# A change to a kernel

A Trainium2 kernel in raw Bass. Each change is traced through the code before it is run; then its result is given, and at the end why.

## The inputs

From the reference program:

~~~python
kernel_name = 'mk_hybrid_d1_jaxref_r8_e5d653'
~~~

The reference program's inputs, by name, type and shape:

~~~text
L0_attn_a_x: float32 [4, 1024, 128]
L0_attn_a_qkv_w: float32 [384, 128]
L0_attn_a_qkv_b: float32 [384]
L0_attn_a_out_w: float32 [128, 128]
L0_attn_a_out_b: float32 [128]
L0_attn_b_Wq_down: float32 [128, 1024]
L0_attn_b_Wk_down: float32 [128, 1024]
L0_attn_b_Wv_down: float32 [128, 1024]
L0_attn_b_Wq_up_c: float32 [64, 4]
L0_attn_b_Wq_up_e: float32 [64, 4]
L0_attn_b_Wk_up_c: float32 [64, 4]
L0_attn_b_Wk_up_e: float32 [64, 4]
L0_attn_b_Wv_up: float32 [64, 8]
L0_attn_b_Wc: float32 [128, 128]
L0_ffn_W_exp: float32 [128, 512]
L0_ffn_b_exp: float32 [512]
L0_ffn_up_weights: float32 [9, 256, 2, 2]
L0_ffn_up_bias: float32 [512]
L0_ffn_down_weights: float32 [9, 256, 2, 2]
L0_ffn_W_con: float32 [512, 128]
L0_ffn_b_con: float32 [128]
L0_ffn_down_bias: float32 [128]
~~~

## The kernel

This version passes the check below. Parts that the changes do not touch are left out, as marked.

~~~python
from contextlib import ExitStack
import numpy as np
import concourse.bass as bass
from concourse import mybir
P = 128
B = 4
T = 1024
D = 128
H = 16
DH = D // H
HG = 4
G = H // HG
KT = T // P
CH = 512
CT = CH // P
NC = T // CH
HID = 512
HC = HID // P
STAGES = 9
LAT = 64
VW = DH + 1
SPLIT = 3
R_SPLIT = SPLIT * SPLIT * DH
R_BIAS = 3 * KT
R_MAX = R_SPLIT + R_BIAS
R_ALL = R_MAX + SPLIT
LEAD = 16
ROWS_LAG = 6
SIDES = 3
EPS = 1e-5
SCALE = float(np.float32(1.0) / np.sqrt(np.float32(DH)))
BIG = 1e30
F32 = mybir.dt.float32
BF16 = mybir.dt.bfloat16
ALU = mybir.AluOpType
ACT = mybir.ActivationFunctionType
AX_X = mybir.AxisListType.X
def attention_plan(causal):
    steps, pieces = [], []
    for qc in range(NC):
        for kb in range(KT):
            lo = max(0, kb * P - qc * CH) if causal else 0
            if lo < CH:
                steps.append((qc, kb, lo))
    for h in range(HG):
        for qt in range(KT):
            for half in range(NC):
                width = min(CH, (qt + 1) * P - half * CH) if causal else CH
                if width > 0:
                    at = qt * P - half * CH
                    pieces.append((h, qt, half, width, at if 0 <= at < width else None))
    return steps, pieces
def build(nc, x, out, wqkv, bqk, bv, wout_a, bout, ident, identb, alibi_q, alibi_k, dist, mask,
          down_t, up, sign, cos, sin, wout_b, w_exp, b_exp, up_w, up_bias, down_w, w_con_t, b_con,
          down_bias):
    ctx = ExitStack()
    with ctx:
        def sb(name, shape, dt=F32):
            return ctx.enter_context(nc.sbuf_tensor(name, shape, dt))
        def sem(name):
            return ctx.enter_context(nc.semaphore(name))
        def sems(name, n):
            return [sem(f"{name}{i}") for i in range(n)]
        def dram(name, shape, dt):
            return nc.dram_tensor(name, shape, dt, kind="Internal").ap()
        X = sb("X", [P, B * KT, D])
        O = sb("O", [P, B * KT, D])
        V = sb("V", [P, B, KT, H * VW])
        QA = sb("QA", [R_ALL, G, HG, T], BF16)
        KA = sb("KA", [R_ALL, G, HG, T], BF16)
        VR = sb("VR", [P, G, KT, HG * VW])
        DIST = sb("DIST", [P, H, P], BF16)
        MASK = sb("MASK", [P, 2, P], BF16)
        IDB = sb("IDB", [P, P], BF16)
        ID = sb("ID", [P, P])
        MX = sb("MX", [P, 2, HG * KT, NC])
        NM = sb("NM", [P, 3, HG * KT])
        MP = sb("MP", [P, 2, SPLIT, HG * KT], BF16)
        MT = sb("MT", [SPLIT * HG * KT, G, P], BF16)
        OT = sb("OT", [P, NC, CH])
        RD = sb("RD", [P, 2, CT * HG])
        WQKV = sb("WQKV", [P, 3, D])
        BQK = sb("BQK", [P, 2])
        BV = sb("BV", [P, D])
        WOUT = sb("WOUT", [P, 2, D])
        BOUT = sb("BOUT", [P, D])
        WB = sb("WB", [P, 5, D])
        UP = sb("UP", [P, 5, DH])
        SIGN = sb("SIGN", [P, DH])
        BD = sb("BD", [P, 5, 2, DH])
        COS = sb("COS", [P, T])
        SIN = sb("SIN", [P, T])
        WUP = sb("WUP", [P, HID])
        BUP = sb("BUP", [P, HC])
        UPB = sb("UPB", [P, HC])
        WDNT = sb("WDNT", [P, HID])
        WDN = sb("WDN", [P, HC, D])
        BEFF = sb("BEFF", [1, HID])
        FB = sb("FB", [P, 2, D])
        HALF = sb("HALF", [P, CT])
        CHAIN = 10 * CH
        WORK = sb("WORK", [P, 2 * CHAIN])
        ROT = WDNT
        SPL = sb("SPL", [P, 2, 2, SPLIT, CH], BF16)
        STATS = sb("STATS", [P, 2, CT, 6])
        MV = sb("MV", [P, 2, CT, 2])
        VE = sb("VE", [P, 2, CT])
        RS = sb("RS", [P, 2, CT])
        def work(j, at, n=1):
            return WORK[:, j * CHAIN + at * CH:j * CHAIN + (at + n) * CH]
        xn = [work(j, 0) for j in range(2)]
        xt = [work(j, 1) for j in range(2)]
        os_ = [work(j, 2) for j in range(2)]
        ott = [work(j, 3) for j in range(2)]
        gel = [work(j, 4, HC) for j in range(2)]
        q32 = [(work(j, 8), os_[j]) for j in range(2)]
        rest = [(work(j, 9), ott[j]) for j in range(2)]
        PR = WORK[:, 0:4 * 2 * CH].rearrange("p (s h q) -> p s h q", s=4, h=2)
        DOWN = O[:, 0:3 * 8, :].rearrange("p (k j) c -> p k j c", k=3)
        at = 8 * CH
        WST = WORK[:, at:at + 4 * CH].rearrange("p (b w) -> p b w", b=2)
        TMP = WORK[:, at + 4 * CH:at + 6 * CH].rearrange("p (b w) -> p b w", b=4)
        YW = WORK[:, at + 6 * CH:at + 8 * CH].rearrange("p (b w) -> p b w", b=2)
        YB = WORK[:, at + 8 * CH:at + 10 * CH].rearrange("p (b w) -> p b w", b=2)
        YC = WORK[:, at + 10 * CH:at + 12 * CH].rearrange("p (b w) -> p b w", b=2)
        PS = ctx.enter_context(nc.psum_tensor("PS", [P, 8, CH], F32))
        SM_BANK, OT_BANK = 4, 7
        qs = [dram(f"qs{i}", [B, SPLIT, DH, H, T], BF16) for i in range(2)]
        ks = [dram(f"ks{i}", [B, SPLIT, DH, H, T], BF16) for i in range(2)]
        x_in = sem("x_in")
        consts_in = sem("consts_in")
        bias_rows_in = sem("bias_rows_in")
        phase = sem("phase")
        setup = sem("setup")
        apart = sem("apart")
        fold = sem("fold")
        folded_pe = sem("folded_pe")
        bfly_in = sems("bfly_in", 2)
        bfly = sem("bfly")
        out_sem = sem("out_sem")
        block = ctx.enter_context(nc.Block())
        ENGINES = 5
        X_LOADS = B + 4
        def wait_apart(e, s, value):
            e.wait_ge(s, value)
            e.sem_inc(apart, 1)
        def end_phase(e, n):
            e.drain().then_inc(phase, 1)
            e.wait_ge(phase, ENGINES * n)
        class Chunks:
            def __init__(self, name, layer, attended, ffn, project):
                self.layer, self.attended, self.ffn, self.project = layer, attended, ffn, project
                self.norms = 2 if ffn and project is not None else 1
                self.turns = self.norms + attended
                self.first_wide = HC if ffn else 0
                self.projections = (0 if project is None else (2 if project == 0 else 4))
                self.wides = self.first_wide + self.projections
                self.split = 3 if project == 0 else 4
                self.lag = 2 if ffn else 1
                self.last_xt = [gel[j][:, 0:CH] if ffn else xt[j] for j in range(2)]
                def two(signal, used=True):
                    return sems(f"{name}_{signal}", 2) if used else None
                self.o_copied = two("o_copied", attended)
                self.x_biased = two("x_biased", attended and layer == 0)
                self.ffn_biased = two("ffn_biased", ffn)
                self.x_added = two("x_added", attended)
                self.stats_done = two("stats_done")
                self.mv_done = two("mv_done")
                self.var_ready = two("var_ready")
                self.rstd_ready = two("rstd_ready")
                self.xn_ready = two("xn_ready")
                self.turn_full = two("turn_full")
                self.turn_free = two("turn_free")
                self.y_full = two("y_full", attended)
                self.y_used = two("y_used", attended)
                self.d_full = two("d_full", ffn)
                self.d_used = two("d_used", ffn)
                self.v_full = two("v_full", project is not None)
                self.v_used = two("v_used", project is not None)
                self.wide_full = two("wide_full")
                self.gelu_done = two("gelu_done", ffn)
                self.proj_used = two("proj_used", project is not None)
                self.split_step = two("split_step", project is not None)
                self.parts_done = two("parts_done", project is not None)
                self.stored = two("stored", project is not None)
        CA = Chunks("pa", 0, 0, 0, 0)
        CB = Chunks("pb", 0, 1, 1, 1)
        CC = Chunks("pc", 1, 1, 1, None)
        def slots(e, c, slot):
            def at(it, k, lag):
                if isinstance(it, int):
                    n = NC * it + k - lag
                    return divmod(n, NC) if 0 <= n < NC * B else None
                back, j = divmod(k - lag, NC)
                return (it + back if back else it), j
            def batch(it):
                for k in range(NC):
                    where = (at(it, k, 0), at(it, k, 1) if c.ffn else None,
                             at(it, k, c.lag) if c.project is not None else None)
                    if any(w is not None for w in where):
                        slot(*where)
            batch(0)
            with e.Fori(1, B) as it:
                batch(it)
            batch(B)
        def bank(j, i):
            return PS[:, 4 * j + i, :]
        def tile0(it, j):
            return it * KT + j * CT
        def blocks(it, j, n=CT, first=0):
            at = tile0(it, j) + first
            return slice(at, at + n) if isinstance(it, int) else bass.ds(at, n)
        def block_of(it):
            return slice(it, it + 1) if isinstance(it, int) else bass.ds(it, 1)
        def chunks_pe(pe, c):
            def turn(it, j, i, src):
                pe.wait_ge(c.turn_free[j], it * c.turns + (i + 1))
                for t in range(CT):
                    mm = pe.transpose(bank(j, 0)[:, t * P:(t + 1) * P], src[:, t * P:(t + 1) * P], ID[:, :])
                mm.then_inc(c.turn_full[j], 1)
            def normed(it, j, k):
                pe.wait_ge(c.xn_ready[j], it * c.norms + (k + 1))
                turn(it, j, c.attended + k, xn[j])
            def wide(it, j, n, lhs, rhs):
                m, own = (n - 2, 1) if n >= 2 else (n - 2 + c.wides, 0)
                if m < c.first_wide:
                    pe.wait_ge(c.gelu_done[j], it * HC + (own * HC + m + 1))
                else:
                    pe.wait_ge(c.proj_used[j], it * c.projections
                               + (own * c.projections + m - c.first_wide + 1))
                pe.matmul(bank(j, 2 + n % 2), lhs, rhs, start=True, stop=True).then_inc(c.wide_full[j], 1)
            def rows(it, j, src, weights, full):
                for t in range(CT):
                    mm = pe.matmul(bank(j, 1)[:, t * P:(t + 1) * P], src[:, t * P:(t + 1) * P], weights,
                                   start=True, stop=True)
                mm.then_inc(full[j], 1)
            weights, VALUES = (WQKV, 2) if c.project == 0 else (WB, 4)
            def do(part, step, *more):
                if part:
                    step(*part, *more)
            def attended(it, j):
                pe.wait_ge(c.o_copied[j], it + 1)
                turn(it, j, 0, os_[j])
            def out_projection(it, j):
                pe.wait_ge(c.turn_free[j], it * c.turns + 2)
                pe.wait_ge(c.d_used[j], it + 1)
                rows(it, j, ott[j], WOUT[:, c.layer, :], c.y_full)
            def expand(it, j, n):
                if n == 0:
                    pe.wait_ge(c.turn_free[j], it * c.turns + (c.attended + 2))
                wide(it, j, n, WUP[:, n * P:(n + 1) * P], xt[j])
            def contract(it, j, tiles):
                if tiles[0] == 0:
                    if c.v_used is not None:
                        pe.wait_ge(c.v_used[j], it + 1)
                    pe.wait_ge(c.y_used[j], it + 2)
                    pe.wait_ge(c.gelu_done[j], it * HC + 2 * HC)
                for t in tiles:
                    for n in range(HC):
                        mm = pe.matmul(bank(j, 1)[:, t * P:(t + 1) * P],
                                       gel[j][:, n * CH + t * P:n * CH + (t + 1) * P],
                                       WDN[:, n, :], start=(n == 0), stop=(n == HC - 1))
                if tiles[-1] == CT - 1:
                    mm.then_inc(c.d_full[j], 1)
            def project(it, j, k):
                if k == 0:
                    pe.wait_ge(c.turn_free[j], it * c.turns + (c.turns + 1))
                wide(it, j, c.first_wide + k, weights[:, k, :], c.last_xt[j])
            def values(it, j):
                pe.wait_ge(c.v_used[j], it + 1)
                if c.ffn:
                    pe.wait_ge(c.d_used[j], it + 2)
                    if isinstance(it, int) and it == B - 1:
                        pe.wait_ge(c.y_used[j], it + 2)
                    else:
                        pe.wait_ge(c.y_used[j], it + 3)
                rows(it, j, c.last_xt[j], weights[:, VALUES, :], c.v_full)
            def slot(first, second, third):
                if c.project == 0:
                    do(third, project, 0)
                    do(third, project, 1)
                    do(third, values)
                    do(first, normed, 0)
                elif c.project == 1:
                    do(second, expand, 0)
                    do(second, expand, 1)
                    do(second, expand, 2)
                    do(third, normed, 1)
                    do(second, expand, 3)
                    do(first, attended)
                    do(third, project, 0)
                    do(first, out_projection)
                    do(third, project, 1)
                    do(second, contract, range(CT))
                    do(third, project, 2)
                    do(third, project, 3)
                    do(first, normed, 0)
                    do(third, values)
                else:
                    do(second, expand, 0)
                    do(first, attended)
                    do(second, expand, 1)
                    do(second, expand, 2)
                    do(first, out_projection)
                    do(second, expand, 3)
                    do(second, contract, range(CT - 1))
                    do(first, normed, 0)
                    do(second, contract, range(CT - 1, CT))
            for j in range(2):
                for s in (c.y_full, c.d_full, c.v_full):
                    if s is not None:
                        pe.sem_inc(s[j], 1)
            slots(pe, c, slot)
        def chunks_act(act, c):
            def turn(it, j, i, dst, readers):
                act.wait_ge(c.turn_full[j], it * c.turns + (i + 1))
                if readers is not None:
                    act.wait_ge(readers[j], it + 1)
                if c.ffn and c.project is not None and i == 0 and (not isinstance(it, int) or it):
                    act.wait_ge(c.stored[j], it * 32 - 31)
                nc.scalar.copy(dst, bank(j, 0)).then_inc(c.turn_free[j], 1)
            def gelu(it, j, n):
                act.wait_ge(c.wide_full[j], it * c.wides + (n + 1))
                if n == 0:
                    act.wait_ge(c.d_full[j], it + 1)
                    if c.v_full is not None:
                        act.wait_ge(c.v_full[j], it + 1)
                nc.scalar.activation(gel[j][:, n * CH:(n + 1) * CH], bank(j, 2 + n % 2), ACT.Gelu,
                                     bias=BUP[:, n:n + 1]).then_inc(c.gelu_done[j], 1)
            def values(it, j):
                act.wait_ge(c.v_full[j], it + 2)
                nc.scalar.copy(values_of(it, j), bank(j, 1).rearrange("p (t h d) -> p t h d", t=CT, h=H))\
                    .then_inc(c.v_used[j], 1)
            def slot(first, second, third):
                if c.project == 0:
                    if first:
                        turn(*first, 0, xt[first[1]], c.v_full)
                    return
                if second:
                    gelu(*second, 0)
                    if c.project == 1:
                        gelu(*second, 1)
                        gelu(*second, 2)
                if third:
                    turn(*third, 2, c.last_xt[third[1]], None)
                if second and c.project == 1:
                    gelu(*second, 3)
                if first:
                    turn(*first, 0, ott[first[1]], c.y_full)
                if second and c.project is None:
                    for n in range(1, HC):
                        gelu(*second, n)
                if first:
                    turn(*first, 1, xt[first[1]], None)
                if third:
                    values(*third)
            for j in range(2):
                act.sem_inc(c.turn_free[j], 1)
                if c.ffn:
                    act.sem_inc(c.gelu_done[j], HC)
            slots(act, c, slot)
        def values_of(it, j):
            return V[:, block_of(it), j * CT:(j + 1) * CT, :]\
                .rearrange("p a t (h w) -> p (a t) h w", h=H)[:, :, :, 0:DH]
        def chunks_pool(pool, c):
            def power(it, j, k):
                pool.wait_ge(c.var_ready[j], it * c.norms + (k + 1))
                nc.gpsimd.tensor_tensor(RS[:, j, :], VE[:, j, :], HALF[:, :], ALU.pow).then_inc(c.rstd_ready[j], 1)
            def bias(it, j, row, sem_):
                xs = X[:, blocks(it, j), :]
                nc.gpsimd.tensor_tensor(xs, xs, row.unsqueeze(1).broadcast_to([P, CT, D]),
                                        ALU.add).then_inc(sem_[j], 1)
            def last_part(it, j, qk):
                pool.wait_ge(c.split_step[j], it * 2 * c.split + (qk + 1) * c.split)
                nc.gpsimd.tensor_tensor(SPL[:, j, qk, 2, :], rest[j][qk], SPL[:, j, qk, 1, :],
                                        ALU.subtract).then_inc(c.parts_done[j], 1)
            def slot(first, second, third):
                if first and c.attended:
                    it, j = first
                    if not isinstance(it, int) or it:
                        wait_apart(pool, c.turn_free[j], it * c.turns - (c.turns - 2))
                        if c.project is not None:
                            wait_apart(pool, c.stored[j], it * 32 - 31)
                    nc.gpsimd.tensor_copy(os_[j].rearrange("p (t d) -> p t d", t=CT),
                                          O[:, blocks(it, j), :]).then_inc(c.o_copied[j], 1)
                    if c.layer == 0:
                        bias(it, j, BOUT[:, :], c.x_biased)
                if first:
                    power(*first, 0)
                if third:
                    last_part(*third, 0)
                if first and c.ffn:
                    it, j = first
                    wait_apart(pool, c.xn_ready[j], it * c.norms + 1)
                    bias(it, j, FB[:, 0, :], c.ffn_biased)
                if second and c.norms == 2:
                    power(*second, 1)
                if third:
                    last_part(*third, 1)
            slots(pool, c, slot)
        def chunks_dve(dve, c):
            adds = c.attended + c.ffn
            def add(it, j, k, full, used, biased):
                dve.wait_ge(full[j], it + 2)
                if biased is not None:
                    dve.wait_ge(biased[j], it + 1)
                xs = X[:, blocks(it, j), :]
                nc.vector.tensor_tensor(xs, bank(j, 1).rearrange("p (t d) -> p t d", t=CT), xs,
                                        ALU.add).then_inc(c.x_added[j], 1)
                dve.wait_ge(c.x_added[j], it * adds + (k + 1))
                dve.sem_inc(used[j], 1)
            def row_of(it, j, t):
                return X[:, blocks(it, j, 1, t), :].rearrange("p a d -> p (a d)")
            def stats(it, j, k):
                for t in range(CT):
                    s = nc.vector.bn_stats(STATS[:, j, t, :], row_of(it, j, t))
                s.then_inc(c.stats_done[j], 1)
                wait_apart(dve, c.stats_done[j], it * c.norms + (k + 1))
                for t in range(CT):
                    s = nc.vector.bn_aggr(MV[:, j, t, :], STATS[:, j, t, :])
                s.then_inc(c.mv_done[j], 1)
                dve.wait_ge(c.mv_done[j], it * c.norms + (k + 1))
                nc.vector.tensor_scalar(VE[:, j, :], MV[:, j, :, 1], EPS, None, ALU.add).then_inc(c.var_ready[j], 1)
            def norm(it, j, k):
                dve.wait_ge(c.rstd_ready[j], it * c.norms + (k + 1))
                dve.wait_ge(c.turn_free[j], it * c.turns + (c.attended + k + 1 if k else 1))
                for t in range(CT):
                    s = nc.vector.tensor_scalar(xn[j][:, t * P:(t + 1) * P], row_of(it, j, t),
                                                MV[:, j, t, 0:1], RS[:, j, t:t + 1], ALU.subtract, ALU.mult)
                s.then_inc(c.xn_ready[j], 1)
            def project(it, j, qk):
                scale = SCALE if qk == 0 else 1.0
                q, r = q32[j][qk], rest[j][qk]
                if qk == 0:
                    dve.wait_ge(c.stored[j], it * 32 + 1)
                if c.project == 0:
                    n = c.first_wide + qk
                    dve.wait_ge(c.wide_full[j], it * c.wides + (n + 1))
                    nc.vector.tensor_scalar(q, bank(j, 2 + n % 2), BQK[:, qk:qk + 1], scale,
                                            ALU.add, ALU.mult).then_inc(c.proj_used[j], 1)
                else:
                    cols = slice(j * CH, (j + 1) * CH)
                    for i, (dst, table) in enumerate(((r, COS), (ROT[:, :], SIN))):
                        n = c.first_wide + 2 * qk + i
                        dve.wait_ge(c.wide_full[j], it * c.wides + (n + 1))
                        nc.vector.scalar_tensor_tensor(out=dst, in0=bank(j, 2 + n % 2), scalar=scale,
                                                       in1=table[:, cols], op0=ALU.mult,
                                                       op1=ALU.mult).then_inc(c.proj_used[j], 1)
                    dve.wait_ge(c.proj_used[j], it * c.projections + (c.projections + 2 * qk + 2))
                    nc.vector.tensor_tensor(q, r, ROT[:, :], ALU.add).then_inc(c.split_step[j], 1)
            def split(it, j, qk):
                q, r, step = q32[j][qk], rest[j][qk], it * 2 * c.split + (qk + 1) * c.split
                if c.project == 0:
                    dve.wait_ge(c.proj_used[j], it * c.projections + (c.projections + qk + 1))
                else:
                    dve.wait_ge(c.split_step[j], step - 3)
                nc.vector.tensor_copy(SPL[:, j, qk, 0, :], q).then_inc(c.split_step[j], 1)
                dve.wait_ge(c.split_step[j], step - 2)
                nc.vector.tensor_tensor(r, q, SPL[:, j, qk, 0, :], ALU.subtract).then_inc(c.split_step[j], 1)
                dve.wait_ge(c.split_step[j], step - 1)
                nc.vector.tensor_copy(SPL[:, j, qk, 1, :], r).then_inc(c.split_step[j], 1)
            def values(it, j):
                dve.wait_ge(c.v_full[j], it + 2)
                nc.vector.tensor_tensor(values_of(it, j), bank(j, 1).rearrange("p (t h d) -> p t h d", t=CT, h=H),
                                        BV[:, :].rearrange("p (h d) -> p h d", h=H).unsqueeze(1)
                                        .broadcast_to([P, CT, H, DH]), ALU.add).then_inc(c.v_used[j], 1)
            def slot(first, second, third):
                if third:
                    project(*third, 0)
                if first:
                    if c.attended:
                        add(*first, 0, c.y_full, c.y_used, c.x_biased if c.layer == 0 else None)
                    stats(*first, 0)
                if third:
                    split(*third, 0)
                if first:
                    norm(*first, 0)
                if second:
                    add(*second, 1, c.d_full, c.d_used, c.ffn_biased)
                    if c.norms == 2:
                        stats(*second, 1)
                if third:
                    project(*third, 1)
                if second and c.norms == 2:
                    norm(*second, 1)
                if third:
                    split(*third, 1)
                    if c.project == 0:
                        values(*third)
            for j in range(2):
                for s in (c.y_used, c.d_used, c.v_used):
                    if s is not None:
                        dve.sem_inc(s[j], 1)
                if c.project is not None:
                    dve.sem_inc(c.proj_used[j], c.projections)
            slots(dve, c, slot)
        def chunks_sp(sp, c):
            def slot(first, second, third):
                if c.project is None and second:
                    it, j = second
                    sp.wait_ge(c.x_added[j], it * 2 + 2)
                    sp.dma_start(out[block_of(it), j * CH:(j + 1) * CH, :]
                                 .rearrange("a (t p) d -> p (a t) d", p=P),
                                 X[:, blocks(it, j), :]).then_inc(out_sem, 16)
                if third:
                    it, j = third
                    for qk, scratch in enumerate((qs[c.project], ks[c.project])):
                        sp.wait_ge(c.parts_done[j], it * 2 + (qk + 1))
                        sp.dma_start(scratch[block_of(it), :, :, :, j * CH:(j + 1) * CH]
                                     .rearrange("a s d h t -> (d h) (a s) t"),
                                     SPL[:, j, qk, :, :]).then_inc(c.stored[j], 16)
            if c.project is not None:
                for j in range(2):
                    sp.sem_inc(c.stored[j], 1)
            slots(sp, c, slot)
            for j in range(2):
                if c.project is not None:
                    sp.wait_ge(c.stored[j], 32 * B + 1)
            if c.project is None:
                sp.wait_ge(out_sem, 16 * NC * B)
        class Attention:
            def __init__(self, layer):
                self.layer = layer
                self.steps, self.pieces = attention_plan(layer == 1)
                self.ns = len(self.steps)
                self.quota = self.shares()
                n = "ab"[layer]
                self.loaded = sems(f"{n}_loaded", G)
                self.maxed = sems(f"{n}_maxed", G)
                self.values = sem(f"{n}_values")
                self.st_full = sem(f"{n}_st_full")
                self.exp_done = sem(f"{n}_exp_done")
                self.pv_done = sem(f"{n}_pv_done")
                self.ot_free = sem(f"{n}_ot_free")
                self.ot_turned = sem(f"{n}_ot_turned")
                self.sm_full = sem(f"{n}_sm_full")
                self.sm_free = sem(f"{n}_sm_free")
# ... lines 538 to 543 left out
                self.total = len(self.steady)
                self.final = [y for y in self.steady if y[2][0] == "out" or y[2][1] < G]
                steady = [k % SIDES for k in range(self.total)]
                before = steady[-self.base:]
# ... lines 548 to 550 left out
            def distances(self, history, slots):
                whole = history + slots
                result = []
                for k in range(len(history), len(whole)):
                    d = next((d for d in range(1, k + 1) if whole[k - d] == whole[k]), None)
                    result.append((whole[k], d))
                return result
            def shares(self):
                n = len(self.pieces)
                cost = [self.pieces[(i + LEAD) % n][3] + 64 for i in range(n)]
                weight = [(CH - lo) * 2 + (256 if 0 <= kb * P - qc * CH < CH else 0) + 64
                          for qc, kb, lo in self.steps]
                quota, i, spent, done = [], 0, 0, 0
                for w in weight:
                    done += w
                    first = i
                    while i < n and spent + cost[i] / 2 < sum(cost) * done / sum(weight):
                        spent += cost[i]
                        i += 1
# ... lines 570 to 572 left out
            def items(self, g, s):
# ... lines 574 to 576 left out
                for p in range(first, first + self.quota[s]):
                    items.append(("piece", p // n + 1, p % n))
                    if p % n == ROWS_LAG - 1:
                        items.append(("rows", p // n))
                half = next(i for i, (qc, _, _) in enumerate(self.steps) if qc == 1)
                if s == half + 3:
                    items.append(("out", g, 0))
                if g and s == 2:
                    items.append(("out", g - 1, 1))
                if g == G - 1 and s == self.ns - 1:
                    items.append(("out", g, 1))
                return items
            def side(self, it, last, g, s):
                items, slots = (self.final, self.slots_final) if last else (self.steady, self.slots_steady)
                return [(it * self.total + (self.base + k), slots[k][0], slots[k][1], x)
                        for k, (gg, ss, x) in enumerate(items) if (gg, ss) == (g, s)]
        AA, AB = Attention(0), Attention(1)
        def batches(e, body):
            with e.Fori(0, B - 1) as it:
                body(it, False)
            body(B - 1, True)
        def unit_of(it, g):
            return (it, g) if g < G else (it + 1, g - G)
        def attention_pe(pe, a):
            ns = a.ns
            def scores(it, g, s, pair, m):
                b, g = unit_of(it, g)
                qc, kb, lo = a.steps[s]
                if s == 0 and pair == 0:
                    pe.wait_ge(a.maxed[g], (b + 1) * 48)
                if m is not None:
                    pe.wait_ge(a.exp_done, m)
                for hh in range(2):
# ... lines 610 to 612 left out
                    mm = pe.matmul(PS[:, 2 * pair + hh, lo:CH], KA[:, g, h, kb * P:(kb + 1) * P],
                                   QA[:, g, h, qc * CH + lo:(qc + 1) * CH], start=True, stop=not has)
                    if has:
                        block = DIST[:, g * HG + h, :] if a.layer == 0 else MASK[:, 0, :]
# ... lines 617 to 619 left out
            def weighted(it, g, s):
                qc, kb, lo = a.steps[s]
                t = it * (G * ns) + (g * ns + s)
                if s == 0:
# ... lines 624 to 626 left out
                pe.wait_ge(a.exp_done, t * 2 + 2)
                last = s + 1 == ns or a.steps[s + 1][0] != qc
                for h in range(HG):
                    mm = pe.matmul(PS[32 * h:32 * h + VW, OT_BANK, lo:CH],
# ... lines 631 to 634 left out
            def side(n, slot, back, item, it=0):
                kind = item[0]
                if back is not None:
                    pe.wait_ge(a.sm_free, n - (back - 1))
                bank_ = PS[:, SM_BANK + slot, :]
                if kind == "piece":
# ... lines 641 to 644 left out
                    mm = pe.matmul(bank_[:, 0:width], QA[0:R_MAX, g, h, qt * P:(qt + 1) * P],
                                   KA[0:R_MAX, g, h, half * CH:half * CH + width],
                                   start=True, stop=diagonal is None)
                    if diagonal is not None:
                        block = DIST[:, g * HG + h, :] if a.layer == 0 else MASK[:, 1, :]
                        mm = pe.matmul(bank_[:, diagonal:diagonal + P], IDB[:, :], block, start=False, stop=True)
# ... lines 651 to 654 left out
                else:
                    o = NC * item[1] + item[2]
                    pe.wait_ge(a.ot_free, it * (G * NC) + (o + 2))
                    for t in range(CT):
                        mm = pe.transpose(bank_[:, t * P:(t + 1) * P], OT[:, item[2], t * P:(t + 1) * P], ID[:, :])
                mm.then_inc(a.sm_full, 1)
# ... lines 661 to 665 left out
            def body(it, last):
                for g in range(G):
                    for s in range(ns):
# ... lines 669 to 672 left out
                        for pair in range(2):
                            if not (last and following[0] == G):
                                scores(it, following[0], following[1], pair, t * 2 + (pair + 1))
                            for x in todo[cuts[pair]:cuts[pair + 1]]:
# ... lines 677 to 681 left out
        def attention_act(act, a):
            ns = a.ns
            def exps(it, g, s, pair, first=False):
                lo = a.steps[s][2]
                t = it * (G * ns) + (g * ns + s)
                act.wait_ge(a.st_full, t * 2 + (pair + 1))
                if not first:
                    act.wait_ge(a.pv_done, t)
                nc.scalar.activation(PR[:, 2 * ((g * ns + s) % 2) + pair, :, lo:CH],
                                     PS[:, 2 * pair:2 * pair + 2, lo:CH], ACT.Exp).then_inc(a.exp_done, 1)
# ... lines 692 to 694 left out
            def body(it, last):
                for g in range(G):
                    for s in range(ns):
                        qc = a.steps[s][0]
                        for pair in range(2):
                            f = (g, s + 1) if s + 1 < ns else (g + 1, 0)
                            if not (last and f[0] == G):
                                exps(it, f[0], f[1], pair)
                        if s + 1 == ns or a.steps[s + 1][0] != qc:
                            t = it * (G * ns) + (g * ns + s)
                            act.wait_ge(a.pv_done, t + 2)
                            act.wait_ge(a.ot_turned, it * (G * NC) + (NC * g + qc + 1))
                            nc.scalar.copy(OT[:, qc, :], PS[:, OT_BANK, :]).then_inc(a.ot_free, 1)
            batches(act, body)
        def attention_dve(dve, a):
            RCHAIN = 5
# ... lines 711 to 723 left out
            def side(it, n, slot, item):
# ... lines 725 to 739 left out
                else:
                    g, qc = item[1], item[2]
                    o = NC * g + qc
                    rows = bank_.rearrange("p (t h r) -> p t h r", t=CT, h=HG)
                    rd = RD[:, qc, :].rearrange("p (t h) -> p t h", t=CT)
                    nc.vector.reciprocal(rd, rows[:, :, :, DH]).then_inc(a.ot_turned, 1)
                    dve.wait_ge(a.ot_turned, it * (G * NC) + (o + 3))
                    dst = O[:, bass.ds(it * KT + qc * CT, CT), g * HG * DH:(g + 1) * HG * DH]
                    nc.vector.tensor_tensor(dst.rearrange("p t (h d) -> p t h d", h=HG), rows[:, :, :, 0:DH],
                                            rd.unsqueeze(3).broadcast_to([P, CT, HG, DH]),
                                            ALU.mult).then_inc(a.sm_free, 1)
            dve.sem_inc(a.ot_turned, 2)
            for n, item in enumerate(a.before):
                side(0, n, a.slots_before[n][0], item)
            def body(it, last):
                for g in range(G):
                    for s in range(ns):
                        for n, slot, _, item in a.side(it, last, g, s):
                            side(it, n, slot, item)
            ns = a.ns
            batches(dve, body)
        def attention_pool(pool, a, extra):
            def values(b, g):
                nc.gpsimd.tensor_copy(VR[:, g, :, :].unsqueeze(1),
                                      V[:, bass.ds(b, 1), :, g * HG * VW:(g + 1) * HG * VW]).then_inc(a.values, 1)
            for g in range(G):
                values(0, g)
            extra(pool)
            with pool.Fori(0, B - 1) as it:
                for g in range(G):
                    wait_apart(pool, a.pv_done, it * (G * a.ns) + ((g + 1) * a.ns + 1))
                    values(it + 1, g)
        def attention_sp(sp, a):
            def load(b, g):
                heads = slice(g * HG, (g + 1) * HG)
                for i in range(SPLIT):
                    for j in range(SPLIT):
                        r = (SPLIT * i + j) * DH
                        sp.dma_start(QA[r:r + DH, g, :, :].rearrange("d h t -> d (h t)"),
                                     qs[a.layer][bass.ds(b, 1), i, :, heads, :].rearrange("a d h t -> (a d) (h t)"))\
                            .then_inc(a.loaded[g], 16)
                    r = SPLIT * i * DH
                    sp.dma_start(KA[r:r + SPLIT * DH, g, :, :].rearrange("d h t -> d (h t)"),
                                 ks[a.layer][bass.ds(b, 1), :, :, heads, :].rearrange("a s d h t -> (a s d) (h t)"))\
                        .then_inc(a.loaded[g], 16)
            def maxima(g, n):
                sp.wait_ge(a.sm_free, n + 1)
                for i in range(SPLIT):
                    sp.dma_start(QA[R_MAX + i:R_MAX + i + 1, g, :, :].rearrange("a h (q t) -> a (h q) t", t=P),
                                 MT[i * HG * KT:(i + 1) * HG * KT, g, :]).then_inc(a.maxed[g], 16)
# ... lines 790 to 792 left out
            def body(it, last):
                for g in range(G):
                    for s in range(a.ns):
                        for n, _, _, item in a.side(it, last, g, s):
                            if item[0] == "rows":
                                maxima(item[1] % G, n)
                    if not last:
                        sp.wait_ge(a.exp_done, it * (2 * G * a.ns) + 2 * (g + 1) * a.ns)
                        load(it + 1, g)
            batches(sp, body)
        def butterflies(pool):
            done = [0]
            def settle():
                pool.wait_ge(bfly, done[0])
            def op(dst, a, b, f):
                nc.gpsimd.tensor_tensor(dst, a, b, f).then_inc(bfly, 1)
                done[0] += 1
            def stage(stage, tensors, w, crossed):
# ... lines 811 to 824 left out
            def load(n):
                src = up_w[n:n + 1, :] if n < STAGES else down_w[2 * STAGES - 1 - n:2 * STAGES - n, :]
                pool.dma_start(WST[:, n % 2, :], src.broadcast_to([P, 4 * HID // 2])).then_inc(bfly_in[n % 2], 16)
# ... lines 828 to 843 left out
        def _(sp):
# ... lines 845 to 874 left out
            chunks_sp(sp, CC)
        @block.gpsimd
        def _(pool):
            nc.gpsimd.memset(HALF[:, :], -0.5).then_inc(fold, 1)
            nc.gpsimd.memset(V[:, :, :, :].rearrange("p b k (h w) -> p (b k h) w", w=VW)[:, :, DH:VW], 1.0)
            nc.gpsimd.memset(MX[:, :, :, :], -3.0e38)
            nc.gpsimd.memset(BD[:, :, :, :], 0.0).then_inc(fold, 1)
            pool.wait_ge(fold, 2)
            chunks_pool(pool, CA)
            end_phase(pool, 1)
            def extra(pool):
                nc.gpsimd.tensor_tensor(FB[:, 0, :], FB[:, 0, :], FB[:, 1, :], ALU.add)
                pool.dma_start(YW[:, 0, :], w_exp).then_inc(consts_in, 16)
                pool.dma_start(YB[0:1, 0, :], b_exp).then_inc(consts_in, 16)
                pool.dma_start(YC[:, 0, :], w_con_t).then_inc(consts_in, 16)
                pool.wait_ge(consts_in, 48)
                butterflies(pool)
            attention_pool(pool, AA, extra)
            end_phase(pool, 2)
            nc.gpsimd.memset(MX[:, :, :, :], -3.0e38)
            end_phase(pool, 3)
            chunks_pool(pool, CB)
# ... lines 897 to 901 left out
        def _(act):
            chunks_act(act, CA)
            act.wait_ge(folded_pe, 1)
            nc.scalar.copy(WB[:, 0:4, :], PS[:, 0, :].rearrange("p (k d) -> p k d", k=4))
            nc.scalar.copy(WB[:, 4, :], PS[:, 1, 0:P])
            end_phase(act, 1)
            attention_act(act, AA)
            end_phase(act, 2)
            act.wait_ge(folded_pe, 2)
            nc.scalar.copy(WDN[:, :, :], PS[:, 0, :].rearrange("p (n d) -> p n d", n=HC))
            end_phase(act, 3)
            chunks_act(act, CB)
# ... lines 914 to 943 left out
        def _(pe):
            pe.wait_ge(x_in, 16 * X_LOADS)
            chunks_pe(pe, CA)
            pe.wait_ge(CA.turn_free[0], B * CA.turns + 1)
            pe.wait_ge(CA.v_used[0], B + 1)
            pe.wait_ge(fold, 4)
# ... lines 950 to 987 left out
def _rope():
    dim = DH // 2
    inv = (np.float32(1.0) / np.float32(10000.0) ** (np.arange(0, dim, 2, dtype=np.float32) / np.float32(dim)))
    freqs = np.arange(T, dtype=np.float32)[:, None] * inv.astype(np.float32)[None, :]
    emb = np.concatenate([freqs, freqs], -1).T
    cos = np.ones((DH, T), np.float32)
    sin = np.zeros((DH, T), np.float32)
    cos[DH // 2:] = np.cos(emb)
    sin[DH // 2:] = np.sin(emb)
    return np.repeat(cos, H, 0), np.repeat(sin, H, 0)
def kernel(**inputs):
# ... lines 999 to 1010 left out
    def down(name):
        return a[name].T.reshape(D // (2 * DH), P, D).transpose(1, 0, 2)
    def up(c, e):
        return np.concatenate([a[c], a[e]], 1)
    swap = [1, 0, 3, 2]
    q_up, k_up = up("attn_b_Wq_up_c", "attn_b_Wq_up_e"), up("attn_b_Wk_up_c", "attn_b_Wk_up_e")
    def swapped(u):
        return np.concatenate([u[:, :4], u[:, 4:][:, swap]], 1)
# ... lines 1019 to 1034 left out
    args = {k[3:]: nc.dram_tensor(k, v.shape, mybir.dt.from_np(v.dtype), kind="ExternalInput").ap()
            for k, v in arrays.items()}
    out = nc.dram_tensor("out", (B, T, D), F32, kind="ExternalOutput").ap()
# ... lines 1038 to 1041 left out
~~~

## The check

Each version is built for the chip and then run in the instruction-level simulator with its race detector on. The run must end, and the outputs must be finite and agree with the reference within bounds. A version can fail by a data race, a semaphore race, a deadlock, NaN or inf, wrong values, a read of memory that it has not written, or a refusal by the build. The simulator fills memory that was never written with NaN and refuses most reads of bytes that still belong to an earlier tile.

## Change 1, to the kernel above

~~~diff
--- before.py
+++ after.py
@@ -331,7 +331,16 @@
                 act.wait_ge(c.v_full[j], it + 2)
                 nc.scalar.copy(values_of(it, j), bank(j, 1).rearrange("p (t h d) -> p t h d", t=CT, h=H))\
                     .then_inc(c.v_used[j], 1)
+            def gather(it, j):
+                if not isinstance(it, int) or it:
+                    act.wait_ge(c.turn_free[j], it * c.turns - (c.turns - 2))
+                    if c.project is not None:
+                        act.wait_ge(c.stored[j], it * 32 - 31)
+                nc.scalar.copy(os_[j].rearrange("p (t d) -> p t d", t=CT),
+                               O[:, blocks(it, j), :]).then_inc(c.o_copied[j], 1)
             def slot(first, second, third):
+                if first and c.attended:
+                    gather(*first)
                 if c.project == 0:
                     if first:
                         turn(*first, 0, xt[first[1]], c.v_full)
@@ -377,12 +386,6 @@
             def slot(first, second, third):
                 if first and c.attended:
                     it, j = first
-                    if not isinstance(it, int) or it:
-                        wait_apart(pool, c.turn_free[j], it * c.turns - (c.turns - 2))
-                        if c.project is not None:
-                            wait_apart(pool, c.stored[j], it * 32 - 31)
-                    nc.gpsimd.tensor_copy(os_[j].rearrange("p (t d) -> p t d", t=CT),
-                                          O[:, blocks(it, j), :]).then_inc(c.o_copied[j], 1)
                     if c.layer == 0:
                         bias(it, j, BOUT[:, :], c.x_biased)
                 if first:
@@ -465,14 +468,12 @@
                                         BV[:, :].rearrange("p (h d) -> p h d", h=H).unsqueeze(1)
                                         .broadcast_to([P, CT, H, DH]), ALU.add).then_inc(c.v_used[j], 1)
             def slot(first, second, third):
-                if third:
-                    project(*third, 0)
                 if first:
                     if c.attended:
                         add(*first, 0, c.y_full, c.y_used, c.x_biased if c.layer == 0 else None)
                     stats(*first, 0)
                 if third:
-                    split(*third, 0)
+                    project(*third, 0)
                 if first:
                     norm(*first, 0)
                 if second:
@@ -481,6 +482,7 @@
                         stats(*second, 1)
                 if third:
                     project(*third, 1)
+                    split(*third, 0)
                 if second and c.norms == 2:
                     norm(*second, 1)
                 if third:
~~~

### Trace

1. The diff, hunk by hunk.
 - `chunks_act`: new `gather(it, j)`, run first in the slot. It copies O blocks into `os_[j]`, waits on `turn_free` and `stored`, and increments `o_copied`.
 - `chunks_pool`: that copy and its two `wait_apart` calls are removed; `bias` into X remains.
 - `chunks_dve` slot, top: `project(*third, 0)` moves from before the first chunk's `add`/`stats` to after them, into the place of `split(*third, 0)`.
 - `chunks_dve` slot, lower: `split(*third, 0)` now follows `project(*third, 1)`. Touched: `q32`, `rest`, ROT, SPL, and the semaphores `proj_used`, `split_step`, `parts_done`.

2. Gather, legality and bytes. `nc.scalar.copy` reads fp32 SBUF (O) and writes fp32 SBUF (`os_`), with shapes [128, 4, 128] on both sides. ScalarE reads and writes SBUF, so the operands are legal. O comes from the attention phase on DVE, and `end_phase` drains every engine before CB and CC begin. The source is ordered.

3. Gather, reuse of `os_[j]`. In CB `turns` = 3 and `turn_free` starts at 1. For it=1 the wait is 3-1 = 2, which is turn 0 of it=0, so PE has finished transposing the old `os_`. For it=3 it is 8 = 1+2*3+1, the same event of it=2. `os_[j]` is also `q32[j][1]`, written for the third chunk. Lag 2 means first=(it,j) shares a slot with third=(it-1,j), so the previous writer was it-2. The wait `stored >= it*32 - 31` gives 33 at it=2: the initial 1 plus both stores of it=0. At it=1 it is 1, met by the initial increment, with no earlier q. In CC the wait is `it*2`: 2 at it=1, which is 1 plus turn 0 of it=0. Both uses close.

4. Does DVE overwrite `os_` before PE reads the gathered data? `project(third, 1)` still follows `add(first)`, which waits for `y_full`. PE issues `out_projection` after `attended`, and it waits on `turn_free >= it*3 + 2`, an ACT copy made after `turn_full`. The transposes are finished by then.

5. Could ACT block itself at the gather? `turn_free` at it*3-1 was incremented by ACT two slots earlier. `stored` for it-2 depends on the DVE, Pool and SP work of the slot two back, and none of that needs ACT's current slot. No cycle appears here. Pool's remaining `bias` adds to X; the first `add` waits on `x_biased`, so that order stays.

6. DVE order against Pool and PE in CB. DVE now runs add(first), stats(first), project 0, norm(first), add(second), stats(second), project 1, split 0, norm(second), split 1. Pool runs the BOUT bias, power(first), last_part 0, FB bias, power(second), last_part 1. Does last_part 0, sitting before power(second), form a cycle? last_part 0 needs split 0, which needs add(second). That needs `ffn_biased` for a chunk biased in the preceding slot, and `d_full` from `contract`. `contract` precedes project k=2 on PE and needs GELU results and buffer-use signals, not last_part 0. norm(second) comes after split 0. PE's projects 2 and 3 wait on `proj_used` from project 0, which precedes add(second). No cycle.

7. Counts in CA, `split` = 3. There `project` increments only `proj_used`. With it=0, split 0 waits `proj_used >= 2+1`, then `split_step >= 1` after its first copy and `>= 2` after the subtraction; it ends at 3. Pool's last_part 0 waits for 3. split 1 takes it to 6. Swapping project 1 and split 0 changes no `split_step` order, so CA closes. A middle trip it=2 starts from 12 with the same offsets.

8. Counts in CB, `split` = 4. Here `project` ends with `nc.vector.tensor_tensor(q, r, ROT[:, :], ALU.add).then_inc(c.split_step[j], 1)`. Each `qk` owns four increments: this add and three in `split`. The old order gave 1 from project 0 and 2, 3, 4 from split 0, then 5 from project 1 and 6, 7, 8 from split 1. Does the new order keep those meanings?
 it=0, new order: project 0 add → 1; project 1 add → 2; split 0 copy into `SPL[:, j, 0, 0, :]` → 3; subtraction into `rest[j][0]` → 4; copy into `SPL[:, j, 0, 1, :]` → 5; split 1 → 6, 7, 8. The total is still 8, but the middle values have moved.

9. Waits inside split 0, `step` = 4.
 - `step - 3` = 1 is project 0's add, correct.
 - After the first copy, `dve.wait_ge(c.split_step[j], step - 2)` = 2 is already met by project 1's add. The subtraction reads `SPL[:, j, 0, 0, :]`, just written by the directly preceding copy, which brings 3. Nothing waits for it.
 - `step - 1` = 3 is met by the first copy, while the last copy reads `rest[j][0]`, written by the subtraction that brings 4.
 Does program order on DVE close this? The Trainium skill's VectorE page says no: the drain between ops does not make a same-engine read-after-write safe, and a semaphore is needed.

10. Pool's side. `pool.wait_ge(c.split_step[j], it * 2 * c.split + (qk + 1) * c.split)` is 4 for it=0, qk=0. That is now the subtraction, not the final copy (5). Pool then reads `rest[j][0]`, which is complete, and `SPL[:, j, 0, 1, :]`, which DVE's last copy may still be writing. These are different engines, and no other wait intervenes. At it=2 the base is 16: Pool waits for 20, the copy brings 21. At it=3, 28 against 29. Every third chunk of CB, both j, has the gap.
 SP's store waits only on `parts_done`, so it inherits a missing order with that copy too.

11. split 1, `step` = 8: waits 5, 6, 7 are met by split 0's last copy, split 1's copy and its subtraction, and Pool's 8 by its last copy. `q32[j][1]` was finished at 2. This half closes.

12. ROT. project 1 now rewrites ROT with only project 0's add between as reader, and in the last slots with no first or second chunk. PE's project k=3 waits for `proj_used`, not for that add. This is a write after a read on one engine; whether the detector counts it need not be settled, given steps 9 and 10.

13. Weighing. The gather holds up, CA runs through unchanged in meaning, and no deadlock was found up to CB's first third chunk. There the shifted `split_step` values leave two same-engine reads and one Pool read unordered with their writers. The counter's increments still come in one fixed order from DVE, so the fault shows as unordered accesses to SPL and `rest` rather than as ambiguous increments. Stale values would be a consequence, met after the race detector. The forecast is a data race in CB, in the SPL split of q.

Verdict before the run: it fails with a data race (chance of passing: 3 in 100).

### Result

The version failed with a data race.

~~~text
RaceCondition: Single-core race (core 0)
READ(SPL) without proper synchronization with prior op WRITE(SPL) which is DVE instruction #1438, but this READ is only synchronized with DVE instructions through #1437.
Prior Instruction I-6381 : DVE TensorCopy wait:S[pb_split_step0]>=R[DVE_tmp_6378] out=[dt.bfloat16@SPL_set:[[6144, 128], [1, 512]]] in=[dt.float32@WORK_set+4096:[[10240, 128], [1, 512]]]  update:S[pb_split_step0]++1
Current Instruction I-6385 : DVE TensorTensor wait:S[pb_split_step0]>=R[DVE_tmp_6382] out=[dt.float32@WORK_set+4608:[[10240, 128], [1, 512]]] in=[dt.float32@WORK_set+4096:[[10240, 128], [1, 512]], dt.bfloat16@SPL_set:[[6144, 128], [1, 512]]] op=AluOpType.subtract  update:S[pb_split_step0]++1
~~~

## Trying a fix

Steps 8 and 9 found this: #1438 is the TensorCopy I-6381 writing SPL, while the subtract I-6385 on `pb_split_step0` is synchronized only through #1437. The repair is to finish q's `split_step` increments before k's begin, covering steps 10 and 12 too.

~~~diff
--- before.py
+++ after.py
@@ -482,6 +482,6 @@
                         stats(*second, 1)
                 if third:
+                    split(*third, 0)
                     project(*third, 1)
-                    split(*third, 0)
                 if second and c.norms == 2:
                     norm(*second, 1)
~~~

The increments return to 1 from q's add, 2 to 4 from its split, then 5 to 8 for k, so the DVE waits and Pool's wait for 4 name their true writers. ROT is rewritten only after `split(*third, 0)` has waited for q's add. The gather and the later `project(*third, 0)` stay. Split 0 needs nothing from project 1, so no new cycle arises; the remaining risk is a race in the untested rest of CB or in CC. Chance of passing: 91 in 100.

The patched version passed the check.

The run confirms that swapping the two calls removes the reported race and hides no second one; the patched version was not run on a chip. The patch cures the fault. It gives up one part of the change, q's split after k's projection; the gather and the later `project(*third, 0)` stay. Renumbering CB's waits in `split` and `last_part`, with a wait for q's add before the `ROT` rewrite, would keep that order too, so q's increments need not all come before k's.

## Why change 1 failed

A wait for a count orders the operations that brought the counter up to it, and what is ordered before them, but nothing later. Before the change, split 0 preceded project 1 in pass CB, so only split 0's first copy could bring the 2 that the subtraction waits for. After it, project 1's add, issued before the copy, brings that 2, so the subtraction's read of `SPL` is no longer ordered after the copy's write.

The deciding arithmetic is in the code. The Trainium skill's VectorE page says the drain does not make a same-engine read-after-write safe. A chip is exposed too, most plainly at Pool's early release. Staleness for this exact pair was not run.

The trace in hindsight. Steps 8 and 9 decided it. The recount of 1, 2, 3, 4, 5 and 6, 7, 8 holds, as do Pool's 20 against 21 and 28 against 29.

Step 12 has a miscount: "in the last slots with no first or second chunk". There is one such slot, k=1 of `batch(B)`; at k=0 the second chunk is n = 7. In that slot nothing in the failing code orders project 0's add before the `ROT` rewrite. The patched version puts split 0, which waits for that add, in front of it.

Step 10's Pool gap was not reached by the failing run; in the patched version Pool's 4 is again brought by split 0's last copy. The patched version keeps the gather and the later project 0, and it passed, so the doubts of steps 5 and 6 about a cycle are settled in the simulator for that order.

To carry over. When a block that increments a shared counter is moved past another that also increments it, keep the order of the increments, renumber the waits whose counts now name another operation, or give the blocks separate counters. Then check each wait, on every engine, against the operation that now brings its value. An unchanged total per trip shows nothing about the values in between.
